# A change to a kernel

A Trainium2 kernel in raw Bass. Each change is traced through the code before it is run; then its result is given, and at the end why.

## The inputs

From the reference program:

~~~python
kernel_name = 'mk_xattn_seq_d2_seqx_r4_e37ab4'
~~~

The reference program's inputs, by name, type and shape:

~~~text
x: float32 [32, 128, 512]
ctx_2048: float32 [32, 128, 512]
mask_Bx1xSxS2_ff0: float32 [32, 1, 128, 128]
L0_xattn_w_qk: float32 [128, 128]
L0_xattn_w_v: float32 [128, 128]
L0_xattn_b_v: float32 [128]
L0_xattn_w_t: float32 [128, 128]
L0_xattn_b_t: float32 [128]
L1_xattn_Wq: float32 [512, 512]
L1_xattn_bq: float32 [512]
L1_xattn_Wk: float32 [512, 128]
L1_xattn_bk: float32 [128]
L1_xattn_Wv: float32 [512, 128]
L1_xattn_bv: float32 [128]
L1_xattn_Wo: float32 [512, 512]
L1_xattn_bo: float32 [512]
L1_xattn_gamma: float32 [512]
L1_xattn_beta: float32 [512]
~~~

## The kernel

This version passes the check below. Parts that the changes do not touch are left out, as marked.

~~~python
from contextlib import ExitStack
import numpy as np
import concourse.bass as bass
from concourse import mybir
F32 = mybir.dt.float32
F32R = mybir.dt.float32r
I32 = mybir.dt.int32
ALU = mybir.AluOpType
ACT = mybir.ActivationFunctionType
AX = mybir.AxisListType
P = 128
B = 32
PAIRS = B // 2
N = 512
KC = N // P
KV = 8
G = 4
HD = 16
# ... lines 19 to 22 left out
A0 = P + 2
# ... lines 24 to 69 stand in the diff
        def sb(name, shape, dt=F32):
            return es.enter_context(nc.sbuf_tensor(name, shape, dt))
        def ps(name, shape):
            return es.enter_context(nc.psum_tensor(name, shape, F32))
# ... lines 74 to 80 stand in the diff
        per_n, ln_eps, quarter, minus_half, three_halves = (
            cst[:, c:c + 1].broadcast_to([P, 2]) for c in range(C_LN, C_ALL))
        ident_r = sb("ident_r", [P, P], F32R)
        cols = sb("cols", [P, G + 3])
        bq_raw, bk_s, bv_s, b0_s = cols[:, 0:G], cols[:, G:G + 1], cols[:, G + 1:G + 2], cols[:, G + 2:G + 3]
        gram_h = sb("gram_h", [P, P], F32R)
        gram_l = sb("gram_l", [P, P], F32R)
        cw_h = sb("cw_h", [P, CW], F32R)
        cw_l = sb("cw_l", [P, CW], F32R)
        cb_s = sb("cb_s", [P, X0])
        att = sb("att", [P, 2, KC, N])
        setup = att[:].rearrange("p a b n -> p (a b n)")
        cw_s = setup[:, 4 * N:4 * N + CW]
        wqk_s, wv_s, wt_s, wtT_s = (setup[:, 5 * N + n * P:5 * N + (n + 1) * P] for n in range(4))
# ... lines 95 to 107 left out
        flag_col = sb("flag_col", [P, 2])
        flag_i = sb("flag_i", [1, 1], I32)
        xs = sb("xs", [P, 2, N])
        ys = sb("ys", [P, 2, N])
# ... lines 112 to 116 left out
        zh = sb("zh", [P, 2, N], F32R)
        zl = sb("zl", [P, 2, N], F32R)
        ta = sb("ta", [P, 2, KC, CW])
        negmax = sb("negmax", [P, 2, KC])
# ... lines 121 to 124 left out
        x2 = sb("x2", [P, KC, 2, P])
        x2h = sb("x2h", [P, KC, 2, P], F32R)
        x2l = sb("x2l", [P, KC, 2, P], F32R)
        eth, etl = x2h, x2l
        kh = sb("kh", [P, 2, P], F32R)
        kl = sb("kl", [P, 2, P], F32R)
        kph = sb("kph", [P, 2, 2, P], F32R)
        kpl = sb("kpl", [P, 2, 2, P], F32R)
        qstack = sb("qstack", [P, KV // 2, 2, G, P], F32R)
        kstack = sb("kstack", [P, 2, KV, P], F32R)
        vts = sb("vts", [P, 2, P])
        v2 = sb("v2", [P, 2, KV, 2 * HD])
        qh = sb("qh", [P, 2, G, P], F32R)
        ql = sb("ql", [P, 2, G, P], F32R)
        maxima = sb("maxima", [P, 2, KV // 2, 2, 2 * G])
# ... lines 140 to 145 stand in the diff
        res, outb = late[:, 0], late[:, 1]
        at = sb("at", [P, N])
        ath = sb("ath", [P, G, P], F32R)
        atl = sb("atl", [P, G, P], F32R)
        bns = sb("bns", [P, 2, 6])
# ... lines 151 to 168 stand in the diff
        x_in = es.enter_context(nc.semaphore("x_in"))
        y_in = es.enter_context(nc.semaphore("y_in"))
        mask_in = es.enter_context(nc.semaphore("mask_in"))
        qstack_in = [es.enter_context(nc.semaphore(f"qstack_in{p}")) for p in range(KV // 2)]
        maxrow_in = [es.enter_context(nc.semaphore(f"maxrow_in{p}")) for p in range(KV // 2)]
# ... lines 174 to 183 left out
        setup_pe = es.enter_context(nc.semaphore("setup_pe"))
        setup_dve = es.enter_context(nc.semaphore("setup_dve"))
# ... lines 186 to 191 left out
        wo_ready = es.enter_context(nc.semaphore("wo_ready"))
        mask_sums_done = es.enter_context(nc.semaphore("mask_sums_done"))
        flag_marks = es.enter_context(nc.semaphore("flag_marks"))
# ... lines 195 to 201 stand in the diff
                return
            eng.wait_ge(sem[name], value)
        RELEASE = {}
# ... lines 205 to 211 stand in the diff
                RELEASE[f"tva{j}{k}"] = ("ta_raw", 4 * j + k, 1)
# ... lines 213 to 229 stand in the diff
            _, prev, back = plan[name]
# ... lines 231 to 242 stand in the diff
            def load_x(pair):
                sp.dma_start(xs[:], x[bass.ts(pair, 2)].rearrange("b c n -> c b n")).then_inc(x_in, 16)
# ... lines 245 to 331 left out
            for j in range(2):
# ... lines 333 to 340 stand in the diff
                wait(pool, "tva_ps", i - 1, 4 * j + 3)
                nc.gpsimd.tensor_tensor(xh[:, j], xs[:, j], one_col, ALU.mult).then_inc(sem["xh_done"], 1)
# ... lines 343 to 402 left out
            def newton_root(q):
# ... lines 404 to 409 left out
                half, t, dev, shift = nv[:, 1], nv[:, 4], nv[:, 5], nv[:, 7]
                wait(pool, "ln_guess", q, 0)
                for old, new in ((yi[:].bitcast(F32), nv[:, 2]), (nv[:, 2], nv[:, 3]), (nv[:, 3], nv[:, 6])):
                    link(op(t, old, old, ALU.mult))
                    link(op(dev, t, half, ALU.mult))
# ... lines 415 to 421 stand in the diff
                    split_x(i + 1, 0)
# ... lines 423 to 437 left out
                if s3 and (s1 or s2):
                    scale_shift(i - 2, 1)
# ... lines 440 to 448 stand in the diff
            for j in range(2):
# ... lines 450 to 461 left out
        @block.tensor
# ... lines 463 to 487 stand in the diff
                mm(o[:, 0:X0], a, cw_l[:, 0:X0], start=False, stop=True).then_inc(sem["tva_ps"], 1)
            def energy(i, plan, j, n):
                name = f"en{j}{n}"
                if n == 0:
# ... lines 492 to 498 stand in the diff
                mm(o, b, zh[:, j], start=False, stop=True).then_inc(sem["en_ps"], 1)
            def attend(i, plan, j, h):
                name = f"b{j}{h}"
                if h == 0:
                    wait(pe, "tv_done", i, j)
# ... lines 504 to 510 stand in the diff
            def ctx_transpose(i, plan, j):
                name = f"et{j}"
                if j == 0:
# ... lines 514 to 543 stand in the diff
                    last = mm(o, wq_l[:, k, g], x2h[:, k], start=False, stop=k == KC - 1)
                last.then_inc(sem["q_ps"], 1)
            def residual_transpose(q, plan, i, j):
                name = f"r{j}"
# ... lines 548 to 554 stand in the diff
                if g == 0:
                    wait(pe, "kb_done", q, 0)
                for j in range(2):
                    for p in range(KV // 2):
                        name = f"mx{g}{p}"
# ... lines 560 to 615 stand in the diff
                    last = mm(o, atl[:, g], wo_h[:, g], start=False, stop=g == G - 1)
                last.then_inc(sem["wo_ps"], 1)
            def iteration(i, plan, s0, s1, s2, masked):
# ... lines 619 to 660 left out
                    energy(i, plan, 1, 3)
# ... lines 662 to 669 stand in the diff
                    attend(i, plan, 0, 0)
                    attend(i, plan, 0, 1)
                if s2:
                    for kv in range(4, KV):
                        scores(q, plan, i, 1, kv, masked)
                if s0:
                    z_project(i, plan, 0)
# ... lines 677 to 687 stand in the diff
                    out_project(q, plan, i, 1)
            iteration(-1, START, True, False, False, False)
# ... lines 690 to 697 stand in the diff
            def rest(masked):
                if masked:
# ... lines 700 to 716 left out
        def _(act):
            ident_f, copy_f, exp_f = ACT.Identity, ACT.Copy, ACT.Exp
# ... lines 719 to 756 stand in the diff
                                         ).then_inc(sem["v2_done"], 1)
            def x2_high(i, j):
                wait(act, "x2_done", i, j)
                wait(act, "v_ps", i, 0)
                nc.scalar.activation(x2h[:, :, j], x2[:, :, j], copy_f).then_inc(sem["x2h_done"], 1)
# ... lines 762 to 781 stand in the diff
                nc.scalar.activation(ath[:], at[:].rearrange("p (g l) -> p g l", g=G), copy_f
                                     ).then_inc(sem["ath_done"], 1)
# ... lines 784 to 789 left out
                                     ).then_inc(sem["nrm_done"], 1)
# ... lines 791 to 802 left out
            def iteration(i, plan, s0, s1, s2, s3, setup=False):
# ... lines 804 to 845 left out
                    exp_energy(i, plan, 1, 3)
# ... lines 847 to 857 stand in the diff
                    z_high(i, plan, 0)
                    z_high(i, plan, 1)
                if s1:
# ... lines 861 to 866 left out
# ... lines 867 to 873 stand in the diff
            iteration(2, FULL, True, True, True, True)
            with act.Fori(3, PAIRS - 1) as i:
                iteration(i, FULL, True, True, True, True)
# ... lines 877 to 880 left out
        def _(dve):
            tt, stt, cp = nc.vector.tensor_tensor, nc.vector.scalar_tensor_tensor, nc.vector.tensor_copy
            nc.vector.memset(cw_s[:, ONE:A0], 0.0)
# ... lines 884 to 899 stand in the diff
            tt(cw_l[:], cw_s, cw_h[:].bitcast(F32), ALU.subtract).then_inc(cw_ready, 1)
# ... lines 901 to 916 left out
            def setup_flag_marks():
                dve.wait_ge(mask_sums_done, 2)
# ... lines 919 to 934 stand in the diff
                wait(dve, "tv_done", i - 1, j)
                nc.vector.reciprocal(rowinv[:, j], rowsum[:, j]).then_inc(sem["rowinv_done"], 1)
            def layer0_out(i, plan, j):
# ... lines 938 to 944 stand in the diff
                nc.vector.reciprocal(colinv[:, j], colneg[:, j]).then_inc(sem["colinv_done"], 1)
                wait(dve, "colinv_done", i, j)
                for m in range(KC):
                    stt(ta[:, j, m, A0:A0 + P], att_v[:, m, 0:P], colinv[:, j, m:m + 1], ta[:, j, m, A0:A0 + P],
                        ALU.mult, ALU.add).then_inc(sem["pre_done"], 1)
                wait(dve, "pre_done", i, 4 * j + 3)
                wait(dve, "x2l_done", i - 1, j)
# ... lines 952 to 982 stand in the diff
                wait(dve, "m_ps", q - 1, 0)
# ... lines 984 to 986 left out
                red(high, heads.unsqueeze(3), AX.X, ALU.max).then_inc(sem["mrow_done"], 1)
                wait(dve, "mrow_done", q, 0)
                red(minus_high, high.bitcast(F32).unsqueeze(3), AX.X, ALU.max, negate=True).then_inc(sem["mrow_done"], 1)
                wait(dve, "mrow_done", q, 1)
                with nc.allow_low_precision(reason="two addends whose difference is rounded once, as the low part"):
                    red(low, maxima[:].rearrange("x t p j m -> x (p j) m t"), AX.X, ALU.add).then_inc(sem["mrow_done"], 1)
# ... lines 993 to 1017 stand in the diff
                nc.vector.bn_stats(bns[:, j], res[:, j]).then_inc(sem["bns_done"], 1)
# ... lines 1019 to 1022 left out
            def finish_last_rows():
# ... lines 1024 to 1029 left out
                tt(outb[:, 1], outb[:, 1], gamma_b[:], ALU.mult).then_inc(last_rows, 1)
                dve.wait_ge(last_rows, 2)
# ... lines 1032 to 1039 stand in the diff
                if s2:
# ... lines 1041 to 1073 left out
                if s1:
# ... lines 1075 to 1077 left out
                    energy_max(i, plan, 1, 2)
# ... lines 1079 to 1090 stand in the diff
                if setup:
                    setup_query_weights()
                    setup_flag_marks()
# ... lines 1094 to 1102 stand in the diff
            setup_kv_weights()
            iteration(0, START, FIRST, True, True, False, False, setup=True)
# ... lines 1105 to 1113 left out
def shape_constants():
    c = np.zeros((P, C_ALL), np.float32)
    c[:, C_ID:C_ID + P] = np.eye(P)
# ... lines 1117 to 1126 stand in the diff
            c[pair * MROWS + row, C_GMASK + g] = 1.0
            c[3 * 32 + row, C_MODD + 2 * j + odd] = 1.0
# ... lines 1129 to 1136 left out
    wo = np.asarray(L1_xattn_Wo).reshape(KV, G, HD, N).transpose(1, 0, 2, 3).reshape(N, N)
# ... lines 1138 to 1152 left out
~~~

## The check

Each version is built for the chip and then run in the instruction-level simulator with its race detector on. The run must end, and the outputs must be finite and agree with the reference within bounds. A version can fail by a data race, a semaphore race, a deadlock, NaN or inf, wrong values, a read of memory that it has not written, or a refusal by the build. The simulator fills memory that was never written with NaN and refuses most reads of bytes that still belong to an earlier tile.

## Change 1, to the kernel above

~~~diff
--- before.py
+++ after.py
@@ -24,46 +24,34 @@
 X0 = A0 + P
 CW = X0 + P
 BW = P + 2
+FLAG = N - 4
+SWAP_HALVES = [(lane + HD) % (2 * HD) for lane in range(2 * HD)]
 MROWS = 2 * 2 * G * 2
 C_ID = 0
 C_KVMASK = C_ID + P
 C_ONES = C_KVMASK + KV
-C_GMASK = C_ONES + 2 * 2 * HD
+C_GMASK = C_ONES + 1
 C_ODD = C_GMASK + G
 C_MODD = C_ODD + 2
 C_LN = C_MODD + 4
 LN_CONSTANTS = (1.0 / N, LN_EPS, 0.25, -0.5, 1.5)
 C_ALL = C_LN + len(LN_CONSTANTS)
-GEN_USES = (
-    [(f"q{g}", 2) for g in range(G)]
-    + [("et0", 1), ("et1", 1), ("r0", 2), ("m", 2), ("mpad", 2), ("r1", 2)]
-    + [("k", 1), ("v", 1)]
-    + [("z0", 0), ("z1", 0), ("wo0", 2), ("vt0", 1), ("vt1", 1), ("wo1", 2)]
+GEN_USES = ()
+WIDE_USES = (
+    [("tva00", 1), ("tva01", 1), ("tva02", 1), ("tva03", 1), ("q0", 2), ("q1", 2), ("en00", 1), ("mx00", 2), ("mx01", 2), ("mx02", 2), ("mx03", 2), ("q2", 2), ("en01", 1), ("mx10", 2), ("mx11", 2), ("mx12", 2), ("mx13", 2), ("q3", 2), ("en02", 1), ("tva10", 1), ("tva11", 1), ("mx20", 2), ("mx21", 2), ("mx22", 2), ("mx23", 2), ("tva12", 1), ("tva13", 1), ("et0", 1), ("et1", 1), ("mx30", 2), ("mx31", 2), ("mx32", 2), ("mx33", 2), ("r0", 2), ("en03", 1), ("en10", 1), ("m", 2), ("r1", 2), ("k", 1), ("v", 1), ("en11", 1), ("en12", 1), ("en13", 1), ("st00", 2), ("st01", 2), ("st02", 2), ("st03", 2), ("st04", 2), ("st05", 2), ("st06", 2), ("st07", 2), ("o00", 2), ("o01", 2), ("st10", 2), ("st11", 2), ("st12", 2), ("st13", 2), ("b00", 1), ("b01", 1), ("st14", 2), ("st15", 2), ("st16", 2), ("st17", 2), ("z0", 0), ("z1", 0), ("wo0", 2), ("o10", 2), ("o11", 2), ("vt", 1), ("b10", 1), ("b11", 1), ("wo1", 2)]
 )
-WIDE_USES = (
-    [(f"tva0{k}", 1) for k in range(KC)]
-    + [("en00", 1)] + [(f"mx0{p}", 2) for p in range(4)] + [("en01", 1)] + [(f"mx1{p}", 2) for p in range(4)]
-    + [("en02", 1)] + [("tva10", 1), ("tva11", 1)] + [(f"mx2{p}", 2) for p in range(4)]
-    + [("tva12", 1), ("tva13", 1)] + [(f"mx3{p}", 2) for p in range(4)]
-    + [("en03", 1), ("en10", 1), ("en11", 1), ("en12", 1), ("en13", 1)]
-    + [(f"st0{kv}", 2) for kv in range(8)]
-    + [(f"st1{kv}", 2) for kv in range(4)] + [("b00", 1), ("b01", 1)]
-    + [(f"st1{kv}", 2) for kv in range(4, KV)] + [("b10", 1), ("b11", 1)]
-)
-GEN_SLOTS, WIDE_SLOTS = 2, 4
-def ring(uses, slots, stages, stages_before):
-    now = [n for n, s in uses if s in stages]
-    before = [n for n, s in uses if s in stages_before]
-    assert len(now) % slots == 0 and len(before) % slots == 0
+GEN_SLOTS, WIDE_SLOTS = 0, 8
+def ring(uses, first, slots, stages, past):
+    at, held = past
+    held = {bank: (name, back + 1) for bank, (name, back) in held.items()}
     plan = {}
-    for at, name in enumerate(now):
-        if at >= slots:
-            plan[name] = (at % slots, now[at - slots], 0)
-        elif before:
-            plan[name] = (at % slots, before[len(before) - slots + at], 1)
-        else:
-            plan[name] = (at % slots, None, 0)
-    return plan
+    for name, stage in uses:
+        if stage in stages:
+            bank = first + at
+            plan[name] = (bank, *held.get(bank, (None, 0)))
+            held[bank] = (name, 0)
+            at = (at + 1) % slots
+    return plan, (at, held)
 def build_xattn(nc, x, ctx, mask, w_qk, w_v, w_t, b_t, Wq, Wk, Wv, Wo, bo, gamma, beta, columns, consts, out):
     es = ExitStack()
     with es:
@@ -74,7 +62,7 @@
         cst = sb("cst", [P, C_ALL])
         ident = cst[:, C_ID:C_ID + P]
         kvmask = cst[:, C_KVMASK:C_KVMASK + KV]
-        ones_eo = cst[:, C_ONES:C_ONES + 4 * HD].rearrange("p (o c) -> p o c", o=2)
+        ones = cst[:, C_ONES:C_ONES + 1]
         gmask = cst[:, C_GMASK:C_GMASK + G]
         parity = cst[:, C_ODD:C_ODD + 2]
         row_heads = cst[96:96 + MROWS, C_MODD:C_MODD + 4]
@@ -140,6 +128,7 @@
         mrow = sb("mrow", [P, KV // 2, 2, 2, 2 * G], F32R)
         mrep = sb("mrep", [P, G, P], F32R)
         prob = sb("prob", [P, KV, G * P])
+        sides = sb("sides", [P, 2, G * P])
         stage_o = prob[:, 0:G]
         stage_kv = x2[:].rearrange("p a j l -> p (a j l)").rearrange("p (w k c) -> p w k c", w=2, k=KC)
         all_masks = prob[:].rearrange("p k n -> p (k n)")
@@ -151,18 +140,15 @@
         mv = sb("mv", [P, 2, 2])
         nv = sb("nv", [P, 8, 2])
         yi = sb("yi", [P, 2], I32)
-        wide = ps("wide", [P, WIDE_SLOTS, N])
-        gen = ps("gen", [P, GEN_SLOTS, N])
-        den = ps("den", [P, N])
-        outt = ps("outt", [P, N])
+        banks = ps("banks", [P, GEN_SLOTS + WIDE_SLOTS, N])
         SEMS = dict(
             xh_done=2, x_split=2, yh_done=2, y_split=2, kb_done=1, kp_done=1, ta_done=4, tv_done=2, xrb_done=2, gam_done=2, out_ready=2, ln_var=6, ln_step=13,
             z_ps=2, tva_ps=8, et_ps=2, k_ps=1, v_ps=1, vt_ps=2, en_ps=8, b_ps=4,
-            q_ps=4, r_ps=2, mx_ps=16, m_ps=1, st_ps=16, den_ps=2, o_ps=2, wo_ps=2,
+            q_ps=4, r_ps=2, mx_ps=16, m_ps=1, st_ps=16, o_ps=4, wo_ps=2,
             zh_done=2, exp_done=8, ta_raw=8, eth_done=2, kh_done=1, vts_done=1, v2_done=4, x2h_done=2,
-            qh_done=4, xr_done=2, prob_done=16, ath_done=2, nrm_done=2,
+            qh_done=4, xr_done=2, prob_done=16, side_done=4, ath_done=2, nrm_done=2,
             zl_done=2, negmax_done=8, rowinv_done=2, colneg_done=2, colinv_done=2, pre_done=8,
-            x2_done=2, x2l_done=2, etl_done=2, kl_done=1, ql_done=4, max_done=16, mrow_done=3, mrep_done=1, dinv_done=2,
+            x2_done=2, x2l_done=2, etl_done=2, kl_done=1, ql_done=4, max_done=16, mrow_done=3, mrep_done=1, den_done=2, swap_done=2, dinv_done=2, val_done=2,
             at_done=2, atl_done=2, res_done=2, bns_done=2, ln_sums=1, ln_guess=1,
         )
         sem = {k: es.enter_context(nc.semaphore(k)) for k in SEMS}
@@ -195,7 +181,7 @@
         flag_ps = es.enter_context(nc.semaphore("flag_ps"))
         last_rows = es.enter_context(nc.semaphore("last_rows"))
         flag_ready = es.enter_context(nc.semaphore("flag_ready"))
-        zeros_ready = es.enter_context(nc.semaphore("zeros_ready"))
+        v2_ones = es.enter_context(nc.semaphore("v2_ones"))
         def wait(eng, name, pair, n):
             value = pair * SEMS[name] + (n + 1)
             if isinstance(value, int) and value <= 0:
@@ -205,7 +191,6 @@
         for j in range(2):
             RELEASE[f"z{j}"] = ("zl_done", j, 0)
             RELEASE[f"et{j}"] = ("etl_done", j, 1)
-            RELEASE[f"vt{j}"] = ("v2_done", 2 * j + 1, 1)
             RELEASE[f"r{j}"] = ("xr_done", j, 2)
             RELEASE[f"wo{j}"] = ("res_done", j, 2)
             for k in range(4):
@@ -213,17 +198,22 @@
                 RELEASE[f"en{j}{k}"] = ("exp_done", 4 * j + k, 1)
             for h in range(2):
                 RELEASE[f"b{j}{h}"] = ("pre_done", 4 * j + 2 * h + 1, 1)
+            for odd in range(2):
+                RELEASE[f"o{j}{odd}"] = ("val_done", j, 2)
             for kv in range(KV):
                 RELEASE[f"st{j}{kv}"] = ("prob_done", 8 * j + kv, 2)
         for g in range(G):
             RELEASE[f"q{g}"] = ("ql_done", g, 2)
             for p in range(KV // 2):
                 RELEASE[f"mx{g}{p}"] = ("max_done", 4 * g + p, 2)
-        RELEASE["m"] = RELEASE["mpad"] = ("mrep_done", 0, 2)
+        RELEASE["m"] = ("mrep_done", 0, 2)
+        RELEASE["vt"] = ("v2_done", 3, 1)
         RELEASE["k"] = ("kl_done", 0, 1)
         RELEASE["v"] = ("vts_done", 0, 1)
-        def plans(stages, before):
-            return {**ring(GEN_USES, GEN_SLOTS, stages, before), **ring(WIDE_USES, WIDE_SLOTS, stages, before)}
+        def plans(stages, past):
+            gen, gen_past = ring(GEN_USES, 0, GEN_SLOTS, stages, past[0])
+            wide, wide_past = ring(WIDE_USES, GEN_SLOTS, WIDE_SLOTS, stages, past[1])
+            return {**gen, **wide}, (gen_past, wide_past)
         def slot(plan, name):
             return plan[name][0]
         def wait_slot(eng, plan, name, i):
@@ -231,12 +221,13 @@
             if prev is not None:
                 signal, n, stage = RELEASE[prev]
                 wait(eng, signal, i - back + 1 - stage, n)
-        START = plans((0,), ())
-        FIRST = plans((0, 1), (0,))
-        SECOND = plans((0, 1, 2), (0, 1))
-        FULL = plans((0, 1, 2), (0, 1, 2))
-        NEXT_TO_LAST = plans((1, 2), (0, 1, 2))
-        LAST = plans((2,), (1, 2))
+        START, past = plans((0,), ((0, {}), (0, {})))
+        FIRST, past = plans((0, 1), past)
+        SECOND, past = plans((0, 1, 2), past)
+        FULL, full_past = plans((0, 1, 2), past)
+        assert [p[0] for p in full_past] == [p[0] for p in past]
+        NEXT_TO_LAST, past = plans((1, 2), full_past)
+        LAST, past = plans((2,), past)
         block = es.enter_context(nc.Block())
         @block.sync
         def _(sp):
@@ -333,8 +324,8 @@
                 sp.wait_ge(out_sem[j], 16 * PAIRS)
         @block.gpsimd
         def _(pool):
-            one_col = ones_eo[:, 0, 0:1].broadcast_to([P, N])
-            nc.gpsimd.memset(v2[:], 0.0).then_inc(zeros_ready, 1)
+            one_col = ones.broadcast_to([P, N])
+            nc.gpsimd.memset(v2[:], 1.0).then_inc(v2_ones, 1)
             def split_x(i, j):
                 if j == 0:
                     pool.wait_ge(x_in, i * 16 + 16)
@@ -415,7 +406,18 @@
                     link(op(t, dev, three_halves, ALU.add))
                     link(op(new, t, old, ALU.mult))
                 link(op(shift, shift, nv[:, 6], ALU.mult))
+            def x2_low(i, j):
+                wait(pool, "x2h_done", i, j)
+                wait(pool, "v_ps", i, 0)
+                nc.gpsimd.tensor_tensor(x2l[:, :, j], x2[:, :, j], x2h[:, :, j].bitcast(F32), ALU.subtract).then_inc(sem["x2l_done"], 1)
+            def at_low(q, j):
+                wait(pool, "ath_done", q, j)
+                wait(pool, "wo_ps", q, j - 1)
+                nc.gpsimd.tensor_tensor(atl[:], at[:].rearrange("p (g l) -> p g l", g=G), ath[:].bitcast(F32), ALU.subtract
+                   ).then_inc(sem["atl_done"], 1)
             def iteration(i, s1, s2, s3, split_next):
+                if s2:
+                    x2_low(i - 1, 1)
                 if s3:
                     variance(i - 2)
                 if split_next:
@@ -440,9 +442,15 @@
                 if s1:
                     scale_values(i, 1)
                     spread_k(i)
+                if s2:
+                    at_low(i - 1, 0)
+                if s1:
+                    x2_low(i, 0)
                 if split_next:
                     split_y(i + 1, 0)
                     split_y(i + 1, 1)
+                if s2:
+                    at_low(i - 1, 1)
             pool.wait_ge(cst_in, 16)
             for j in range(2):
                 split_x(0, j)
@@ -463,25 +471,25 @@
         def _(pe):
             mm = nc.tensor.matmul
             pe.wait_ge(wqk_in, 16)
-            mm(gen[:, 0, 0:P], wqk_s, wqk_s, start=True, stop=True)
+            mm(banks[:, 0, 0:P], wqk_s, wqk_s, start=True, stop=True)
             pe.wait_ge(w0_in, 16 * 4)
             pe.wait_ge(cst_in, 16)
-            nc.tensor.transpose(den[:, 0:P], wt_s, ident).then_inc(setup_pe, 1)
+            nc.tensor.transpose(banks[:, 4, 0:P], wt_s, ident).then_inc(setup_pe, 1)
             pe.wait_ge(setup_dve, 2)
-            mm(wide[:, 0, 0:P], wv_s, wtT_s, start=True, stop=True)
-            mm(outt[:, 0:P], b0_s.broadcast_to([P, P]), wtT_s, start=True, stop=True).then_inc(setup_pe, 1)
+            mm(banks[:, 5, 0:P], wv_s, wtT_s, start=True, stop=True)
+            mm(banks[:, 6, 0:P], b0_s.broadcast_to([P, P]), wtT_s, start=True, stop=True).then_inc(setup_pe, 1)
             pe.wait_ge(setup_dve, 3)
             def z_project(i, plan, j):
                 wait(pe, "x_split", i + 1, j)
                 wait_slot(pe, plan, f"z{j}", i)
-                o = gen[:, slot(plan, f"z{j}")]
+                o = banks[:, slot(plan, f"z{j}")]
                 mm(o, gram_h[:], xh[:, j], start=True, stop=False)
                 mm(o, gram_h[:], xl[:, j], start=False, stop=False)
                 mm(o, gram_l[:], xh[:, j], start=False, stop=True).then_inc(sem["z_ps"], 1)
             def tva_project(i, plan, j, k):
                 name = f"tva{j}{k}"
                 wait_slot(pe, plan, name, i)
-                o = wide[:, slot(plan, name)]
+                o = banks[:, slot(plan, name)]
                 a, b = xh[:, j, bass.ts(k, P)], xl[:, j, bass.ts(k, P)]
                 mm(o[:, 0:CW], a, cw_h[:], start=True, stop=False)
                 mm(o[:, 0:CW], b, cw_h[:], start=False, stop=False)
@@ -492,7 +500,7 @@
                     wait(pe, "zl_done", i, j)
                     wait(pe, "y_split", i, j)
                 wait_slot(pe, plan, name, i)
-                o = wide[:, slot(plan, name)]
+                o = banks[:, slot(plan, name)]
                 a, b = yh[:, j, bass.ts(n, P)], yl[:, j, bass.ts(n, P)]
                 mm(o, a, zh[:, j], start=True, stop=False)
                 mm(o, a, zl[:, j], start=False, stop=False)
@@ -504,7 +512,7 @@
                 wait_slot(pe, plan, name, i)
                 for half in range(2):
                     m = 2 * h + half
-                    o = wide[:, slot(plan, name), half * 256:half * 256 + BW]
+                    o = banks[:, slot(plan, name), half * 256:half * 256 + BW]
                     for n in range(KC):
                         last = mm(o, att[:, j, n, bass.ts(m, P)], ta[:, j, n, 0:BW], start=n == 0, stop=n == KC - 1)
                 last.then_inc(sem["b_ps"], 1)
@@ -514,30 +522,31 @@
                     pe.wait_ge(y_in, i * 16 + 16)
                 wait_slot(pe, plan, name, i)
                 for k in range(KC):
-                    last = nc.tensor.transpose(gen[:, slot(plan, name), bass.ts(k, P)], ys[:, j, bass.ts(k, P)], ident)
+                    last = nc.tensor.transpose(banks[:, slot(plan, name), bass.ts(k, P)], ys[:, j, bass.ts(k, P)], ident)
                 last.then_inc(sem["et_ps"], 1)
             def kv_project(i, plan, name, n, done):
                 if isinstance(i, int) and i == 0:
                     pe.wait_ge(wkv_ready, 1)
                 wait(pe, "etl_done", i, 1)
                 wait_slot(pe, plan, name, i)
-                o = gen[:, slot(plan, name), 0:2 * P]
+                o = banks[:, slot(plan, name), 0:2 * P]
                 for k in range(KC):
                     mm(o, wkv_h[:, n, k], eth[:, k], start=k == 0, stop=False)
                     mm(o, wkv_h[:, n, k], etl[:, k], start=False, stop=False)
                     last = mm(o, wkv_l[:, n, k], eth[:, k], start=False, stop=k == KC - 1)
                 last.then_inc(sem[done], 1)
-            def v_transpose(i, plan, j):
-                name = f"vt{j}"
+            def v_transpose(i, plan):
                 wait(pe, "vts_done", i, 0)
-                wait_slot(pe, plan, name, i)
-                nc.tensor.transpose(gen[:, slot(plan, name), 0:P], vts[:, j], ident).then_inc(sem["vt_ps"], 1)
+                wait_slot(pe, plan, "vt", i)
+                for j in range(2):
+                    nc.tensor.transpose(banks[:, slot(plan, "vt"), bass.ts(j, P)], vts[:, j], ident
+                                        ).then_inc(sem["vt_ps"], 1)
             def q_project(q, plan, i, g):
                 name = f"q{g}"
                 if g == 0:
                     wait(pe, "x2l_done", q, 1)
                 wait_slot(pe, plan, name, i)
-                o = gen[:, slot(plan, name), 0:2 * P]
+                o = banks[:, slot(plan, name), 0:2 * P]
                 for k in range(KC):
                     mm(o, wq_h[:, k, g], x2h[:, k], start=k == 0, stop=False)
                     mm(o, wq_h[:, k, g], x2l[:, k], start=False, stop=False)
@@ -548,7 +557,7 @@
                 wait(pe, "x2_done", q, j)
                 wait_slot(pe, plan, name, i)
                 for k in range(KC):
-                    last = nc.tensor.transpose(gen[:, slot(plan, name), bass.ts(k, P)], x2[:, k, j], ident)
+                    last = nc.tensor.transpose(banks[:, slot(plan, name), bass.ts(k, P)], x2[:, k, j], ident)
                 last.then_inc(sem["r_ps"], 1)
             def max_scores(q, plan, i, g, masked):
                 wait(pe, "ql_done", q, g)
@@ -560,56 +569,52 @@
                         if j == 0:
                             wait_slot(pe, plan, name, i)
                         rows = slice(32 * p, 32 * p + 32)
-                        last = mm(wide[:, slot(plan, name), 2 * P * j:2 * P * (j + 1)], qh[rows, j, g], kph[rows, j],
+                        last = mm(banks[:, slot(plan, name), 2 * P * j:2 * P * (j + 1)], qh[rows, j, g], kph[rows, j],
                                   start=True, stop=not masked)
                         if j == 1 and not masked:
                             last.then_inc(sem["mx_ps"], 1)
                 if masked:
                     for p in range(KV // 2):
                         for j in range(2):
-                            last = mm(wide[:, slot(plan, f"mx{g}{p}"), 2 * P * j:2 * P * (j + 1)], ident,
+                            last = mm(banks[:, slot(plan, f"mx{g}{p}"), 2 * P * j:2 * P * (j + 1)], ident,
                                       mk[:, j].unsqueeze(1).broadcast_to([P, 2, P]), start=False, stop=True)
                         last.then_inc(sem["mx_ps"], 1)
             def max_spread(q, plan, i):
                 wait(pe, "mrow_done", q, 2)
                 wait_slot(pe, plan, "m", i)
-                wait_slot(pe, plan, "mpad", i)
-                mm(gen[:, slot(plan, "m")], mrow[:].rearrange("x p j t m -> x (p j t m)"),
+                mm(banks[:, slot(plan, "m")], mrow[:].rearrange("x p j t m -> x (p j t m)"),
                    ident_r[:].unsqueeze(1).broadcast_to([P, G, P]), start=True, stop=True).then_inc(sem["m_ps"], 1)
             def scores(q, plan, i, j, kv, masked):
                 name = f"st{j}{kv}"
                 if j == 0 and kv == 0:
                     pe.wait_ge(kstack_in, (q + 1) * 16 * 3 * (KV // 2))
-                if j == 0 and kv % 2 == 0:
-                    pe.wait_ge(qstack_in[kv // 2], (q + 1) * 16 * 3)
-                    pe.wait_ge(maxrow_in[kv // 2], (q + 1) * 16)
+                odd, p = kv // 4, kv % 4
+                if j == 0 and odd == 0:
+                    pe.wait_ge(qstack_in[p], (q + 1) * 16 * 3)
+                    pe.wait_ge(maxrow_in[p], (q + 1) * 16)
                 wait_slot(pe, plan, name, i)
-                o = wide[:, slot(plan, name)]
-                last = mm(o, kstack[:, j, kv], qstack[:, kv // 2, j], start=True, stop=not masked)
+                o = banks[:, slot(plan, name)]
+                last = mm(o, kstack[:, j, 2 * p + odd], qstack[:, p, j], start=True, stop=not masked)
                 if masked:
                     last = mm(o, mk[:, j], ident.unsqueeze(1).broadcast_to([P, G, P]), start=False, stop=True)
                 last.then_inc(sem["st_ps"], 1)
-            def weigh(q, j, dst, operand, done):
-                wait(pe, "prob_done", q, 8 * j + 7)
-                wait(pe, "at_done", q, j - 1)
-                for odd in range(2):
-                    for p in range(KV // 2):
-                        last = mm(dst[32 * p:32 * p + 32, :], operand(2 * p + odd, odd), prob[:, 2 * p + odd],
-                                  start=odd == 0, stop=odd == 1, tile_position=(0, 32 * p))
-                last.then_inc(sem[done], 1)
-            def denominators(q, j):
-                weigh(q, j, den, lambda kv, odd: ones_eo[:, odd], "den_ps")
-            def values(q, j):
-                if j == 0:
+            def values(q, plan, i, j, odd):
+                name = f"o{j}{odd}"
+                if j == 0 and odd == 0:
                     wait(pe, "v2_done", q, 3)
-                weigh(q, j, outt, lambda kv, odd: v2[:, j, kv], "o_ps")
+                wait(pe, "prob_done", q, 8 * j + 4 * odd + 3)
+                wait_slot(pe, plan, name, i)
+                for p in range(KV // 2):
+                    last = mm(banks[32 * p:32 * p + 32, slot(plan, name)], v2[:, j, 2 * p + odd], prob[:, 2 * p + odd],
+                              start=True, stop=True, tile_position=(0, 32 * p))
+                last.then_inc(sem["o_ps"], 1)
             def out_project(q, plan, i, j):
                 name = f"wo{j}"
                 if isinstance(i, int) and i == 1 and j == 0:
                     pe.wait_ge(wo_ready, 1)
                 wait(pe, "atl_done", q, j)
                 wait_slot(pe, plan, name, i)
-                o = gen[:, slot(plan, name)]
+                o = banks[:, slot(plan, name)]
                 for g in range(G):
                     mm(o, ath[:, g], wo_h[:, g], start=g == 0, stop=False)
                     mm(o, ath[:, g], wo_l[:, g], start=False, stop=False)
@@ -662,8 +667,8 @@
                 if s2:
                     for kv in range(KV):
                         scores(q, plan, i, 0, kv, masked)
-                    denominators(q, 0)
-                    values(q, 0)
+                    values(q, plan, i, 0, 0)
+                    values(q, plan, i, 0, 1)
                     for kv in range(4):
                         scores(q, plan, i, 1, kv, masked)
                 if s1:
@@ -677,11 +682,10 @@
                     z_project(i, plan, 1)
                 if s2:
                     out_project(q, plan, i, 0)
-                    denominators(q, 1)
-                    values(q, 1)
-                if s1:
-                    v_transpose(i, plan, 0)
-                    v_transpose(i, plan, 1)
+                    values(q, plan, i, 1, 0)
+                    values(q, plan, i, 1, 1)
+                if s1:
+                    v_transpose(i, plan)
                     attend(i, plan, 1, 0)
                     attend(i, plan, 1, 1)
                 if s2:
@@ -690,8 +694,9 @@
             pe.wait_ge(cw_ready, 1)
             iteration(0, FIRST, True, True, False, False)
             pe.wait_ge(flag_marks, 1)
-            mm(den[0:1, 0:1], flag_col[:, 0:1], ones_eo[:, 0, 0:1], start=True, stop=False)
-            mm(den[0:1, 0:1], flag_col[:, 1:2], ones_eo[:, 0, 0:1], start=False, stop=True).then_inc(flag_ps, 1)
+            flag = banks[0:1, slot(FIRST, "b11"), FLAG:FLAG + 1]
+            mm(flag, flag_col[:, 0:1], ones[:, 0:1], start=True, stop=False)
+            mm(flag, flag_col[:, 1:2], ones[:, 0:1], start=False, stop=True).then_inc(flag_ps, 1)
             pe.wait_ge(wq_ready, 1)
             pe.wait_ge(flag_ready, 1)
             any_mask = pe.value_load(flag_i[0:1, 0:1], min_val=0, max_val=1)
@@ -719,38 +724,38 @@
             def z_high(i, plan, j):
                 wait(act, "z_ps", i + 1, j)
                 wait(act, "en_ps", i, 4 * j + 3)
-                nc.scalar.activation(zh[:, j], gen[:, slot(plan, f"z{j}")], copy_f).then_inc(sem["zh_done"], 1)
+                nc.scalar.activation(zh[:, j], banks[:, slot(plan, f"z{j}")], copy_f).then_inc(sem["zh_done"], 1)
             def exp_energy(i, plan, j, n):
                 wait(act, "negmax_done", i, 4 * j + n)
                 wait(act, "b_ps", i - 1, 2 * j + 1)
-                nc.scalar.activation(att[:, j, n], wide[:, slot(plan, f"en{j}{n}")], exp_f,
+                nc.scalar.activation(att[:, j, n], banks[:, slot(plan, f"en{j}{n}")], exp_f,
                                      bias=negmax[:, j, n:n + 1], accum_out=rowsum[:, j, n:n + 1]
                                      ).then_inc(sem["exp_done"], 1)
             def tva_raw(i, plan, j, k):
                 wait(act, "tva_ps", i, 4 * j + k)
                 wait(act, "b_ps", i - 1, 2 * j + 1)
                 wait(act, "x2_done", i - 1, j)
-                nc.scalar.activation(ta[:, j, k], wide[:, slot(plan, f"tva{j}{k}"), 0:CW], copy_f
+                nc.scalar.activation(ta[:, j, k], banks[:, slot(plan, f"tva{j}{k}"), 0:CW], copy_f
                                      ).then_inc(sem["ta_raw"], 1)
             def ctx_high(i, plan, j):
                 wait(act, "et_ps", i, j)
                 wait(act, "q_ps", i - 1, 3)
-                nc.scalar.activation(eth[:, :, j], gen[:, slot(plan, f"et{j}")].rearrange("p (k s) -> p k s", k=KC),
+                nc.scalar.activation(eth[:, :, j], banks[:, slot(plan, f"et{j}")].rearrange("p (k s) -> p k s", k=KC),
                                      copy_f).then_inc(sem["eth_done"], 1)
             def k_high(i, plan):
                 wait(act, "k_ps", i, 0)
                 wait(act, "kb_done", i - 1, 0)
-                nc.scalar.activation(kh[:], gen[:, slot(plan, "k"), 0:2 * P].rearrange("p (j s) -> p j s", j=2),
+                nc.scalar.activation(kh[:], banks[:, slot(plan, "k"), 0:2 * P].rearrange("p (j s) -> p j s", j=2),
                                      ident_f, bias=bk_s).then_inc(sem["kh_done"], 1)
             def v_biased(i, plan):
                 wait(act, "v_ps", i, 0)
                 wait(act, "vt_ps", i - 1, 1)
-                nc.scalar.activation(vts[:], gen[:, slot(plan, "v"), 0:2 * P].rearrange("p (j s) -> p j s", j=2),
+                nc.scalar.activation(vts[:], banks[:, slot(plan, "v"), 0:2 * P].rearrange("p (j s) -> p j s", j=2),
                                      ident_f, bias=bv_s).then_inc(sem["vts_done"], 1)
             def v_place(i, plan, j):
                 wait(act, "vt_ps", i, j)
-                wait(act, "o_ps", i - 1, 1)
-                src = gen[:, slot(plan, f"vt{j}"), 0:P].rearrange("p (k o d) -> p k o d", o=2, d=HD)
+                wait(act, "o_ps", i - 1, 3)
+                src = banks[:, slot(plan, "vt"), bass.ts(j, P)].rearrange("p (k o d) -> p k o d", o=2, d=HD)
                 dst = v2[:, j].rearrange("p (k o) c -> p k o c", o=2)
                 for odd in range(2):
                     nc.scalar.activation(dst[:, :, odd, HD * odd:HD * odd + HD], src[:, :, odd], copy_f
@@ -762,20 +767,31 @@
             def q_high(q, plan, g):
                 wait(act, "q_ps", q, g)
                 wait(act, "st_ps", q - 1, 15)
-                nc.scalar.activation(qh[:, :, g], gen[:, slot(plan, f"q{g}"), 0:2 * P].rearrange("p (j l) -> p j l", j=2),
+                nc.scalar.activation(qh[:, :, g], banks[:, slot(plan, f"q{g}"), 0:2 * P].rearrange("p (j l) -> p j l", j=2),
                                      ident_f, bias=bq_s[:, g:g + 1]).then_inc(sem["qh_done"], 1)
             def residual(q, plan, j):
                 wait(act, "r_ps", q, j)
                 wait(act, "nrm_done", q - 1, j)
-                nc.scalar.activation(res[:, j], gen[:, slot(plan, f"r{j}")], copy_f).then_inc(sem["xr_done"], 1)
+                nc.scalar.activation(res[:, j], banks[:, slot(plan, f"r{j}")], copy_f).then_inc(sem["xr_done"], 1)
             def exp_scores(q, plan, j, kv):
                 wait(act, "st_ps", q, 8 * j + kv)
-                if kv == 0:
-                    wait(act, "o_ps", q, j - 1)
+                odd, p = kv // 4, kv % 4
+                if p == 0:
+                    wait(act, "o_ps", q, 2 * (j - 1) + odd)
                     if isinstance(q, int) and q == 0 and j == 0:
                         act.wait_ge(wo_ready, 1)
-                nc.scalar.activation(prob[:, kv], wide[:, slot(plan, f"st{j}{kv}")], exp_f
+                nc.scalar.activation(prob[:, 2 * p + odd], banks[:, slot(plan, f"st{j}{kv}")], exp_f
                                      ).then_inc(sem["prob_done"], 1)
+            def keep_denominators(q, plan, j):
+                wait(act, "o_ps", q, 2 * j)
+                wait(act, "at_done", q, j - 1)
+                nc.scalar.activation(sides[:, 0], banks[:, slot(plan, f"o{j}0")], ident_f, scale=parity[:, 1:2]
+                                     ).then_inc(sem["side_done"], 1)
+            def keep_values(q, plan, j):
+                wait(act, "o_ps", q, 2 * j + 1)
+                wait(act, "at_done", q, j - 1)
+                nc.scalar.activation(sides[:, 1], banks[:, slot(plan, f"o{j}1")], ident_f, scale=parity[:, 1:2]
+                                     ).then_inc(sem["side_done"], 1)
             def at_high(q, j):
                 wait(act, "at_done", q, j)
                 wait(act, "wo_ps", q, j - 1)
@@ -847,11 +863,15 @@
                 if s2:
                     for kv in range(KV):
                         exp_scores(q, plan, 0, kv)
+                    keep_denominators(q, plan, 0)
+                    keep_values(q, plan, 0)
                     for kv in range(4):
                         exp_scores(q, plan, 1, kv)
                     at_high(q, 0)
                     for kv in range(4, KV):
                         exp_scores(q, plan, 1, kv)
+                    keep_denominators(q, plan, 1)
+                    keep_values(q, plan, 1)
                 if s1:
                     x2_high(i, 0)
                 if s0:
@@ -867,7 +887,7 @@
                 if s2:
                     at_high(q, 1)
             act.wait_ge(w0_in, 16 * 4)
-            act.wait_ge(zeros_ready, 1)
+            act.wait_ge(v2_ones, 1)
             iteration(-1, START, True, False, False, False)
             iteration(0, FIRST, True, True, False, False, setup=True)
             iteration(1, SECOND, True, True, True, False)
@@ -884,16 +904,16 @@
             nc.vector.memset(cb_s[:, ONE:ONE + 1], 1.0)
             nc.vector.memset(cb_s[:, ONE + 1:ONE + 2], 0.0)
             dve.wait_ge(setup_pe, 1)
-            cp(gram_h[:], gen[:, 0, 0:P]).then_inc(setup_dve, 1)
-            cp(wtT_s, den[:, 0:P]).then_inc(setup_dve, 1)
+            cp(gram_h[:], banks[:, 0, 0:P]).then_inc(setup_dve, 1)
+            cp(wtT_s, banks[:, 4, 0:P]).then_inc(setup_dve, 1)
             dve.wait_ge(setup_dve, 1)
-            tt(gram_l[:], gen[:, 0, 0:P], gram_h[:].bitcast(F32), ALU.subtract).then_inc(setup_dve, 1)
+            tt(gram_l[:], banks[:, 0, 0:P], gram_h[:].bitcast(F32), ALU.subtract).then_inc(setup_dve, 1)
             dve.wait_ge(cst_in, 16)
             cp(cw_s[:, X0:CW], ident)
-            cp(cw_s[:, A0:X0], den[:, 0:P])
+            cp(cw_s[:, A0:X0], banks[:, 4, 0:P])
             dve.wait_ge(setup_pe, 2)
-            cp(cb_s[:, 0:P], outt[:, 0:P])
-            cp(cw_s[:, 0:P], wide[:, 0, 0:P]).then_inc(setup_dve, 1)
+            cp(cb_s[:, 0:P], banks[:, 6, 0:P])
+            cp(cw_s[:, 0:P], banks[:, 5, 0:P]).then_inc(setup_dve, 1)
             dve.wait_ge(setup_dve, 4)
             cp(cw_h[:], cw_s).then_inc(setup_dve, 1)
             dve.wait_ge(setup_dve, 5)
@@ -919,16 +939,16 @@
                 nc.vector.tensor_scalar(flag_col[:], mask_sums[:], 0.0, None, ALU.not_equal).then_inc(flag_marks, 1)
             def setup_flag_value():
                 dve.wait_ge(flag_ps, 1)
-                nc.vector.tensor_scalar(flag_i[:], den[0:1, 0:1], 1.0, None, ALU.min).then_inc(flag_ready, 1)
+                nc.vector.tensor_scalar(flag_i[:], banks[0:1, slot(FIRST, "b11"), FLAG:FLAG + 1], 1.0, None, ALU.min).then_inc(flag_ready, 1)
             def z_low(i, plan, j):
                 wait(dve, "zh_done", i + 1, j)
                 wait(dve, "en_ps", i, 4 * j + 3)
-                tt(zl[:, j], gen[:, slot(plan, f"z{j}")], zh[:, j].bitcast(F32), ALU.subtract
+                tt(zl[:, j], banks[:, slot(plan, f"z{j}")], zh[:, j].bitcast(F32), ALU.subtract
                    ).then_inc(sem["zl_done"], 1)
             def energy_max(i, plan, j, n):
                 wait(dve, "en_ps", i, 4 * j + n)
                 wait(dve, "exp_done", i - 1, 4 * j + n)
-                nc.vector.tensor_reduce(negmax[:, j, n:n + 1], wide[:, slot(plan, f"en{j}{n}")],
+                nc.vector.tensor_reduce(negmax[:, j, n:n + 1], banks[:, slot(plan, f"en{j}{n}")],
                                         AX.X, ALU.max, negate=True).then_inc(sem["negmax_done"], 1)
             def row_inverse(i, j):
                 wait(dve, "exp_done", i, 4 * j + 3)
@@ -938,7 +958,7 @@
                 wait(dve, "b_ps", i, 2 * j + 1)
                 first, second = slot(plan, f"b{j}0"), slot(plan, f"b{j}1")
                 assert second == first + 1
-                att_v = wide[:, first:first + 2].rearrange("p a (b c) -> p (a b) c", b=2)
+                att_v = banks[:, first:first + 2].rearrange("p a (b c) -> p (a b) c", b=2)
                 nc.vector.tensor_scalar(colneg[:, j], att_v[:, :, ONE], -1.0, -COL_EPS, ALU.mult, ALU.add
                                         ).then_inc(sem["colneg_done"], 1)
                 wait(dve, "colneg_done", i, j)
@@ -952,31 +972,27 @@
                 wait(dve, "r_ps", i - 1, j)
                 stt(x2[:, :, j], ta[:, j, :, A0:A0 + P], 0.0, ta[:, j, :, X0:CW], ALU.max, ALU.add
                     ).then_inc(sem["x2_done"], 1)
-            def x2_low(i, j):
-                wait(dve, "x2h_done", i, j)
-                wait(dve, "v_ps", i, 0)
-                tt(x2l[:, :, j], x2[:, :, j], x2h[:, :, j].bitcast(F32), ALU.subtract).then_inc(sem["x2l_done"], 1)
             def ctx_low(i, plan, j):
                 wait(dve, "eth_done", i, j)
                 wait(dve, "q_ps", i - 1, 3)
-                tt(etl[:, :, j], gen[:, slot(plan, f"et{j}")].rearrange("p (k s) -> p k s", k=KC),
+                tt(etl[:, :, j], banks[:, slot(plan, f"et{j}")].rearrange("p (k s) -> p k s", k=KC),
                    eth[:, :, j].bitcast(F32), ALU.subtract).then_inc(sem["etl_done"], 1)
             def k_low(i, plan):
                 wait(dve, "kh_done", i, 0)
                 wait(dve, "kp_done", i - 1, 0)
-                stt(kl[:], gen[:, slot(plan, "k"), 0:2 * P].rearrange("p (j s) -> p j s", j=2), bk_s,
+                stt(kl[:], banks[:, slot(plan, "k"), 0:2 * P].rearrange("p (j s) -> p j s", j=2), bk_s,
                     kh[:].bitcast(F32), ALU.add, ALU.subtract).then_inc(sem["kl_done"], 1)
             def q_low(q, plan, g):
                 wait(dve, "qh_done", q, g)
                 wait(dve, "st_ps", q - 1, 15)
-                stt(ql[:, :, g], gen[:, slot(plan, f"q{g}"), 0:2 * P].rearrange("p (j l) -> p j l", j=2),
+                stt(ql[:, :, g], banks[:, slot(plan, f"q{g}"), 0:2 * P].rearrange("p (j l) -> p j l", j=2),
                     bq_s[:, g:g + 1], qh[:, :, g].bitcast(F32), ALU.add, ALU.subtract).then_inc(sem["ql_done"], 1)
             def score_max(q, plan, g, p):
                 wait(dve, "mx_ps", q, 4 * g + p)
                 if g == 0 and p == 0:
                     wait(dve, "mrow_done", q - 1, 2)
                 nc.vector.tensor_reduce(maxima[:, 0, p, :, 2 * g:2 * g + 2],
-                                        wide[:, slot(plan, f"mx{g}{p}")].rearrange("x (j o s) -> x j o s", j=2, o=2),
+                                        banks[:, slot(plan, f"mx{g}{p}")].rearrange("x (j o s) -> x j o s", j=2, o=2),
                                         AX.X, ALU.max, negate=True).then_inc(sem["max_done"], 1)
             def max_split(q):
                 wait(dve, "max_done", q, 15)
@@ -993,25 +1009,29 @@
             def max_rows(q, plan):
                 wait(dve, "m_ps", q, 0)
                 wait(dve, "st_ps", q - 1, 15)
-                tt(mrep[:], gen[:, slot(plan, "m")].rearrange("p (g l) -> p g l", g=G),
+                tt(mrep[:], banks[:, slot(plan, "m")].rearrange("p (g l) -> p g l", g=G),
                    gmask.unsqueeze(2).broadcast_to([P, G, P]), ALU.mult).then_inc(sem["mrep_done"], 1)
+            def join_sides(q, plan, j):
+                even, odd = (banks[:, slot(plan, f"o{j}{o}")] for o in range(2))
+                wait(dve, "side_done", q, 2 * j)
+                wait(dve, "o_ps", q, 2 * j + 1)
+                stt(sides[:, 0], odd, parity[:, 0:1], sides[:, 0], ALU.mult, ALU.add).then_inc(sem["den_done"], 1)
+                wait(dve, "den_done", q, j)
+                wait(dve, "side_done", q, 2 * j + 1)
+                stt(sides[:, 1], even, parity[:, 0:1], sides[:, 1], ALU.mult, ALU.add).then_inc(sem["val_done"], 1)
+                nc.vector.stream_shuffle(sides[:, 0], sides[:, 0], SWAP_HALVES).then_inc(sem["swap_done"], 1)
             def inverse_denominators(q, j):
-                wait(dve, "den_ps", q, j)
-                wait(dve, "atl_done", q + j - 1, 1 - j)
-                nc.vector.reciprocal(at[:], den[:]).then_inc(sem["dinv_done"], 1)
+                wait(dve, "swap_done", q, j)
+                nc.vector.reciprocal(sides[:, 0], sides[:, 0]).then_inc(sem["dinv_done"], 1)
             def weigh_out(q, j):
                 wait(dve, "dinv_done", q, j)
-                wait(dve, "o_ps", q, j)
-                tt(at[:], outt[:], at[:], ALU.mult).then_inc(sem["at_done"], 1)
-            def at_low(q, j):
-                wait(dve, "ath_done", q, j)
-                wait(dve, "wo_ps", q, j - 1)
-                tt(atl[:], at[:].rearrange("p (g l) -> p g l", g=G), ath[:].bitcast(F32), ALU.subtract
-                   ).then_inc(sem["atl_done"], 1)
+                wait(dve, "val_done", q, j)
+                wait(dve, "atl_done", q + j - 1, 1 - j)
+                tt(at[:], sides[:, 1], sides[:, 0], ALU.mult).then_inc(sem["at_done"], 1)
             def residual_add(q, plan, j):
                 wait(dve, "wo_ps", q, j)
                 wait(dve, "xrb_done", q, j)
-                tt(res[:, j], gen[:, slot(plan, f"wo{j}")], res[:, j], ALU.add).then_inc(sem["res_done"], 1)
+                tt(res[:, j], banks[:, slot(plan, f"wo{j}")], res[:, j], ALU.add).then_inc(sem["res_done"], 1)
             def row_statistics(q, j):
                 wait(dve, "res_done", q, j)
                 wait(dve, "ln_var", q - 1, 5)
@@ -1032,8 +1052,6 @@
                 tt(outb[:, 1], outb[:, 1], beta_b[:], ALU.add).then_inc(last_rows, 1)
             def iteration(i, past, plan, s0, s1, s2, s3, setup=False):
                 q = i - 1
-                if s2:
-                    x2_low(q, 1)
                 if s3:
                     residual_add(i - 2, past, 1)
                     row_statistics(i - 2, 1)
@@ -1079,12 +1097,11 @@
                     energy_max(i, plan, 1, 3)
                     row_inverse(i, 1)
                 if s2:
+                    join_sides(q, plan, 0)
                     inverse_denominators(q, 0)
                     weigh_out(q, 0)
-                    at_low(q, 0)
                 if s1:
                     layer0_out(i, plan, 0)
-                    x2_low(i, 0)
                 if s0:
                     z_low(i, plan, 0)
                     z_low(i, plan, 1)
@@ -1094,9 +1111,9 @@
                 if s2:
                     residual_add(q, plan, 0)
                     row_statistics(q, 0)
+                    join_sides(q, plan, 1)
                     inverse_denominators(q, 1)
                     weigh_out(q, 1)
-                    at_low(q, 1)
                 if s1:
                     layer0_out(i, plan, 1)
             iteration(-1, None, START, True, False, False, False)
@@ -1117,10 +1134,7 @@
     for k in range(KV):
         c[HD * k:HD * (k + 1), C_KVMASK + k] = 1.0
         c[HD * k:HD * (k + 1), C_ODD + k % 2] = 1.0
-    ones = c[:, C_ONES:C_ONES + 4 * HD].reshape(P, 2, 2 * HD)
-    ones[:, 0, :HD] = 1.0
-    ones[:, 1, HD:] = 1.0
-    c[:, C_ONES:C_ONES + 4 * HD] = ones.reshape(P, -1)
+    c[:, C_ONES] = 1.0
     for pair in range(KV // 2):
         for row in range(MROWS):
             j, g, odd = row // (4 * G), row // 2 % G, row % 2
~~~

### Trace

1. Hunks in order.
 - Constants: `C_ONES` shrinks to one column. `WIDE_USES` becomes one 72-entry list over 8 banks, and `ring` now carries its position and holders across plans.
 - Allocation: `sides` [P,2,512] F32 is added. `banks` (8 banks) replaces `wide`, `gen`, `den` and `outt`.
 - Semaphores: `o_ps`=4, `side_done`=4, and new `den_done`, `swap_done`, `val_done`. `den_ps` goes, and `zeros_ready` becomes `v2_ones`.
 - Releases: `o{j}{odd}` on `val_done`, one `vt` on `v2_done` 3.
 - Pool: `v2` is filled with 1.0. `x2_low` and `at_low` move here from DVE.
 - PE: setup uses banks 0, 4, 5, 6. `v_transpose` puts both j in one bank, `values` is split by parity, and the flag goes into column 508 of b11's bank.
 - ACT: `keep_denominators` and `keep_values`; `exp_scores` goes evens first.
 - DVE: `join_sides` with a shuffle, then `inverse_denominators` and `weigh_out` on `sides`.

2. Ring arithmetic. START: z0→0, z1→1, position 2. FIRST has 27 uses and ends at (2+27)%8=5. It gives b00=6, b01=7, z0=0, z1=1, vt=2, b10=3, b11=4. SECOND has 27+45=72 uses, 0 mod 8, so position stays 5 and `assert [p[0] for p in full_past]` holds. In FULL, b00 is index 57, bank 6; b01 is 7; b10 (69) is bank 2; b11 is 3. NEXT_TO_LAST drops z0 and z1, so b10=0, b11=1. `assert second == first + 1` holds in every plan with b.

3. Does slot reuse order later writers? In FULL, st14 (59) follows o00 (51) and waits `val_done` 0. wo0 (65) follows b00 and waits `pre_done` 1. o10 follows b01, and wo1 (71) follows z0. In `join_sides`, `val_done` comes after `side_done` 2j+1 and `den_done`, so it covers all four reads of the two o banks. FIRST's en02 takes bank 0 after START's z0 and waits `zl_done` with value 1. The PE order of the early q and mx calls is left out.

4. Denominator algebra. `v2` even heads hold values in lanes 0–15 and ones in 16–31; odd heads the reverse. `sides[:,0]` = even·parity1 + odd·parity0 gives denominators in swapped halves, and `SWAP_HALVES` returns them. `sides[:,1]` = odd·parity1 + even·parity0 gives values. Each `stt` has one PSUM tensor and one SBUF tensor, which is legal. The values are right.

5. Reuse of `sides`. Both keeps wait `at_done` (q, j-1); for q=0, j=0 the value is 0, and for j=1 it is 2q+1. The shuffle follows `wait(dve, "den_done", q, j)`, the reciprocal waits `swap_done`, and the product waits `dinv_done`, `val_done` and `atl_done`. These bytes are ordered.

6. Pool moves. `x2_low` reads and writes SBUF only. It waits `x2h_done` and `v_ps`, so the `etl` alias has been consumed. `ctx_low` waits `q_ps` (i-1, 3), and `layer0_out` waits `x2l_done` (i-1, j). `at_low` waits `ath_done` and `wo_ps`. A cycle through Pool? `at_low(i-1,0)` precedes `x2_low(i,0)`. PE's `out_project(q,0)` needs only the former, and `values(q,1,·)` then lets ACT reach `x2_high(i,0)`. No cycle appears in the printed lines.

7. `exp_scores` maps kv to head 2p+odd, and PE uses the same map. `values` waits `prob_done` 8j+4·odd+3. Overwriting a parity's `prob` waits `o_ps` 2(j-1)+odd. That closes. `v2` ones: ACT waits `v2_ones`, and PE waits `v2_done` 3 from ACT.

8. Setup banks. DVE reads banks 0 and 4 while PE writes 5 and 6, so banks are distinct. `cw_ready` precedes the tva writes into 4, 5 and 6.

9. PSUM by bank, not byte. The Trainium skill's PSUM page states that any two of TensorE write, ScalarE and VectorE access on one bank and quadrant collide even at disjoint columns, reads against reads included. `v_transpose` issues j=0 and j=1 into one bank, each with `.then_inc(sem["vt_ps"], 1)`. `v_place(i, plan, 0)` waits only `vt_ps` for j=0, at i=0 value 1, then reads that bank (2 in FIRST). Is the second transpose finished by then? `wait(act, "o_ps", i - 1, 3)` concerns the previous pair and comes earlier. Nothing printed orders PE's j=1 write against ACT's j=0 read; formerly vt0 and vt1 had separate slots.

10. The flag matmul writes column 508 of b11's bank, 4, partition 0. PE waits `flag_marks`, set by DVE in `setup_flag_marks()`. DVE runs `layer0_out(0, plan, 1)` afterwards, and it reads banks 3 and 4 once `b_ps` rises. PE goes from `attend(0,…,1,1)` straight to the flag. Does a wait on `pre_done` stand before it? None is printed, so a PE write and DVE reads share bank 4 and quadrant 0. The bytes differ (b11 uses 0–129 and 256–385), so data are intact by address; the bank is not guarded.

11. `join_sides` reads `odd` after `side_done` 2j and `o_ps` 2j+1. ACT's next instruction after side 2j is `keep_values`, which reads the same odd bank. DVE waits `side_done` 2j+1 only for the second `stt`. So ACT and DVE read one bank at nearly the same moment, every pair. Elsewhere the code serialises such pairs, as `z_low` does through `zh_done` and `energy_max` through `negmax_done`.

12. Space: `sides` adds 4096 bytes per partition; the full SBUF total cannot be formed. PSUM stays at 8 banks, 16 KiB.

13. Weighing: byte ordering, values and slot order hold, and no cycle is visible. Three same-bank pairs have lost their ordering: the vt bank, the flag in b11's bank, and the odd output bank. A detector that judges PSUM by bank would be expected to report first the pair met in iteration 0, vt or the flag. A detector that judges only bytes would let the version through, so some doubt remains. The forecast is a PSUM bank conflict.

Verdict before the run: it fails with a data race (chance of passing: 42 in 100).

### Result

The version failed with a data race.

~~~text
PsumBankConflict: PSUM bank conflict (core 0): Activation READ(banks) and the earlier PE WRITE(banks) both use PSUM bank 2, partitions 0-31, and nothing orders them: the earlier instruction is PE instruction #114 and engine Activation is only synchronized with PE instructions through #113.
Prior Instruction I-1133 :  PE Matmult out=[dt.float32@banks_set+1152:[[4096, 128], [1, 128]]] in=[dt.float32@cst_set:[[152, 128], [1, 128]], dt.float32@vts_set+128:[[256, 128], [1, 128]]] start_tensor_calc=True stop_tensor_calc=True is_transpose=True tile_size=(128, 128) tile_position=(0, 0)  update:S[vt_ps]++1
Current Instruction I-4317 : ACT Activation wait:S[vt_ps]>=1 out=[dt.float32@v2_set:[[512, 128], [64, 4], [1, 16]]] in=[dt.float32@banks_set+1024:[[4096, 128], [32, 4], [1, 16]], 0, 1, 0] func=ActivationFunctionType.Copy  update:S[v2_done]++1
~~~

## Trying a fix

Step 9 found this fault: PE #114 is the `j=1` transpose at `banks_set+1152`, while Activation's read at `banks_set+1024` waits only `vt_ps>=1`, hence #113. The read must wait for both transposes. Steps 10 and 11 name the same slip at `flag` and in `join_sides`.

~~~diff
--- before.py
+++ after.py
@@ -695,4 +695,5 @@
             iteration(0, FIRST, True, True, False, False)
             pe.wait_ge(flag_marks, 1)
+            wait(pe, "pre_done", 0, 7)
             flag = banks[0:1, slot(FIRST, "b11"), FLAG:FLAG + 1]
             mm(flag, flag_col[:, 0:1], ones[:, 0:1], start=True, stop=False)
@@ -754,5 +755,5 @@
                                      ident_f, bias=bv_s).then_inc(sem["vts_done"], 1)
             def v_place(i, plan, j):
-                wait(act, "vt_ps", i, j)
+                wait(act, "vt_ps", i, 1)
                 wait(act, "o_ps", i - 1, 3)
                 src = banks[:, slot(plan, "vt"), bass.ts(j, P)].rearrange("p (k o d) -> p k o d", o=2, d=HD)
@@ -1014,5 +1015,5 @@
             def join_sides(q, plan, j):
                 even, odd = (banks[:, slot(plan, f"o{j}{o}")] for o in range(2))
-                wait(dve, "side_done", q, 2 * j)
+                wait(dve, "side_done", q, 2 * j + 1)
                 wait(dve, "o_ps", q, 2 * j + 1)
                 stt(sides[:, 0], odd, parity[:, 0:1], sides[:, 0], ALU.mult, ALU.add).then_inc(sem["den_done"], 1)
~~~

Both transposes now precede either copy, `pre_done` 8 puts the reads of `b11` before the flag, and `side_done` 2j+1 puts `keep_values` before the read of `odd`. Each awaited event needs nothing that stands behind its new wait in the printed lines. The second wait on `side_done` merely repeats the first. No space is added. The left-out order of early PE calls and the place of `setup_flag_value` leave some risk, yet passing is likelier. Chance of passing: 83 in 100.

The patched version passed the check.

The run confirms that the patched version passes, though it was not run on a chip. The patch cures the reported fault: both copies in `v_place` now wait for the second transpose, which gives up the overlap of the first copy with that transpose. The new waits before the flag and in `join_sides` supply the orders that steps 10 and 11 find missing, but no run tested either alone. The call of `setup_flag_value` is in left-out lines; that it does not deadlock with the new wait on `pre_done` is shown only by the pass.

## Why change 1 failed

The rule is on the Trainium skill's PSUM page: a TensorE write and a ScalarE read in one bank and quadrant at once collide at disjoint columns too. So each write by PE must be ordered before or after each access by another engine to the same bank and quadrant, whatever the columns. Here the second transpose does not wait for the first copy, so the copy has to wait for it.

The same page says that matmuls complete in program order, so one wait for the second transpose covers both. The wait on `o_ps` has value 0 at i=0 and is skipped.

Before the change separate slots kept each transpose away from the other's reader. The flag went into `den`, away from the b banks, and `outt` was read by DVE alone in the printed lines.

On a chip. It would raise `PSUM_COLLISION`, and the read can return wrong data, if the two overlap in time. Nothing prevents that; not run on a chip.

The trace in hindsight. Step 9 decided it: the right lines, the wait value 1, bank 2, and the missing order between the two transposes' bank and its first reader.

Step 8 is false in "cw_ready precedes the tva writes into 4, 5 and 6". In FIRST the tva uses take banks 2, 3, 4, 5 and then 1, 2, 3, 4; bank 6 first goes to en00. The conclusion there does not depend on it.

The result settles the doubt in step 13: for two engines in PSUM the detector judges by bank and quadrant, not by bytes alone.

Steps 10 and 11 name further unordered pairs. The failing run stopped at the conflict in the vt bank and reports neither, and the patched version orders both, so no run shows whether the check objects to either.

To carry over. When two PSUM tiles with separate slots are packed into one bank, check that every write into that bank is ordered before or after every access by another engine to the same quadrant, even where the columns are disjoint. Where the later write does not wait for the reader of the first part, that reader must wait for the later write.
